# A change to a kernel

A Trainium2 kernel in raw Bass. Each change is traced through the code before it is run; then its result is given, and at the end why.

## The inputs

From the reference program:

~~~python
kernel_name = 'mk_gnn_preln_d2_gnn_r32_f0a046'
~~~

The reference program's inputs, by name, type and shape:

~~~text
x: float32 [3125, 128]
src: int32 [53125]
dst: int32 [53125]
L0_gnn_enc_w1: float32 [128, 128]
L0_gnn_enc_b1: float32 [128]
L0_gnn_enc_w2: float32 [128, 128]
L0_gnn_enc_b2: float32 [128]
L0_gnn_conv_w: float32 [5, 128, 128]
L0_gnn_gru_wih: float32 [384, 128]
L0_gnn_gru_whh: float32 [384, 128]
L0_gnn_gru_bih: float32 [384]
L0_gnn_gru_bhh: float32 [384]
L0_gnn_dec_w1: float32 [128, 128]
L0_gnn_dec_b1: float32 [128]
L0_gnn_dec_w2: float32 [128, 128]
L0_gnn_dec_b2: float32 [128]
L1_gnn_W1: float32 [256, 128]
L1_gnn_b1: float32 [256]
L1_gnn_W2: float32 [128, 256]
L1_gnn_b2: float32 [128]
~~~

## The kernel

This version passes the check below. Parts that the changes do not touch are left out, as marked.

~~~python
import concourse.bass as bass
from concourse import mybir
from contextlib import ExitStack
def gnn_kernel(nc, x, src, dst, enc_w1T, enc_b1, enc_w2T, enc_b2, conv_wT, gru_wihT, gru_whhT,
               gru_bih, gru_bhh, dec_w1T, dec_b1, dec_w2T, dec_b2, l1_w1T, l1_b1, l1_w2T, l1_b2, out):
    F32, F16, BF16, I32 = mybir.dt.float32, mybir.dt.float16, mybir.dt.bfloat16, mybir.dt.int32
    FP8 = mybir.dt.float8e3
    ALU, ACT, AX = mybir.AluOpType, mybir.ActivationFunctionType, mybir.AxisListType
    N, F = x.shape
    E = src.shape[0]
    L = conv_wT.shape[0]
    G = 3 * F
    HID = l1_w1T.shape[1]
    P = 128
    GP = 125
    PM = GP // 16 * 16
    T = N // GP
    assert T * GP == N and (N + P - 1) // P == T
    FT = N // P
    LR = N - FT * P
    rows = lambda t: min(P, N - t * P)
    NG = (N + 2 * P - 1) // (2 * P)
    FG = N // (2 * P)
    TL = 2 * NG
    rows2 = lambda u: min(P, (N - 2 * P * (u // 2) - u % 2 + 1) // 2)
    nodes = lambda u, n0=0: slice(2 * P * (u // 2) + u % 2 - n0, 2 * P * (u // 2) + u % 2 - n0 + 2 * rows2(u) - 1, 2)
    SC = FT * P + 64
# ... lines 28 to 52 left out
    TC = 4
    CH = [(t, min(TC, T - t)) for t in range(0, T, TC)]
    NC = len(CH)
    width = lambda c: min(TC * P, N - TC * P * c)
    CU = [(TC * c, min(TC, TL - TC * c)) for c in range(NC)]
    parts = lambda c: [(CU[c][0], CU[c][1], P)] if rows2(CU[c][0]) == P else [
        (u, 1, rows2(u)) for u in range(CU[c][0], CU[c][0] + CU[c][1])]
    NORMS = [(0, 4), (4, NC)]
    S0 = 64.0
# ... lines 62 to 67 stand in the diff
        def sb(name, shape, dt):
            return ctx.enter_context(nc.sbuf_tensor(name, shape, dt))
        def sem(name):
            return ctx.enter_context(nc.semaphore(name))
# ... lines 72 to 82 left out
        AT = sb("AT", [128, T * DP + 256 * NG - DP], FP8)
        CT = sb("CT", [128, NG * SC * 2], FP8)
        HT = sb("HT", [128, N], F32)
        H16 = sb("H16", [128, 2, TL, 2, F], F16)
# ... lines 87 to 98 stand in the diff
        nS = sb("nS", [128, TC * P], F32)
        bias = sb("bias", [128, 16], F32)
        dec1 = sb("dec1", [128, F], F32)
        dec2 = sb("dec2", [128, F], F32)
        dec2b = sb("dec2b", [128, F], F32)
        yS = sb("yS", [128, TC * F], F32)
        deg = sb("deg", [128, T], F32)
        dinv = sb("dinv", [128, T], F32)
        dinvs = sb("dinvs", [128, TL], F32)
        dinvU = sb("dinvU", [128, TL], F32)
        stat = sb("stat", [128, TC, 6], F32)
# ... lines 110 to 118 stand in the diff
        (B_R, B_Z, B_HN, B_IN, B_E1, B_E2, B_D1, B_L1) = range(8)
        PS = [ctx.enter_context(nc.psum_tensor(f"PS{i}", [128, 512], F32)) for i in range(8)]
# ... lines 121 to 168 left out
        onesL = late([128, 128], F32)
        dinvB = late([128, N], F32)
        U32 = late([P, TL, F], F32)
        OUT = late([P, TL, F], F32)
        V16 = H16[:, 0, :, :, :]
        Z16 = late([P, TL, 2 * F], F16).rearrange("p t (h f) -> p t h f", h=2)
# ... lines 175 to 193 left out
        AGG, RB, ZB, NB, IB, TB, CB = (0, 1), 2, 3, 4, 5, 6, 7
# ... lines 195 to 210 left out
        keys_ready = sem("keys_ready"); keys_transposed = sem("keys_transposed")
# ... lines 212 to 218 stand in the diff
        variances_ready = sem("variances_ready"); roots_ready = sem("roots_ready")
# ... lines 220 to 226 left out
        sum_ready = sem("sum_ready"); sum_copied = sem("sum_copied"); hidden_product = sem("hidden_product")
        reset_product = sem("reset_product"); update_product = sem("update_product")
        input_product = sem("input_product"); reset_gate = sem("reset_gate"); update_gate = sem("update_gate")
        new_gate = sem("new_gate"); reset_hidden = sem("reset_hidden"); new_input = sem("new_input")
        state_ready = sem("state_ready"); state_hi = sem("state_hi")
        state_lo = sem("state_lo")
# ... lines 233 to 243 stand in the diff
        sum2_copied = sem("sum2_copied"); sum2_transposed = sem("sum2_transposed")
        output_ready = sem("output_ready")
        check_ready = sem("check_ready"); check_summed = sem("check_summed"); flag_ready = sem("flag_ready")
# ... lines 247 to 250 left out
        gvariances_ready = sem("gvariances_ready"); groots_ready = sem("groots_ready")
# ... lines 252 to 268 left out
        def general_vector(dve):
            n = [0]
            def link(ins):
                n[0] += 1
                ins.then_inc(general_chain, 1)
                dve.wait_ge(general_chain, n[0])
            def norm(k):
# ... lines 276 to 278 left out
                nc.vector.tensor_scalar(mv[0:GP, 0:T, 1], mv[0:GP, 0:T, 1], 1e-5, None, ALU.add).then_inc(gvariances_ready, 1)
# ... lines 280 to 282 left out
            def edges(first, to, frm, fi, ti):
                with dve.Fori(0, T) as k:
                    dve.wait_ge(gedges_loaded, (first + k + 1) * 32)
                    dve.sem_inc(general_tick, 1)
                    with dve.Fori(0, EC) as i:
# ... lines 288 to 290 left out
                        else:
                            b = dve.value_load(ebuf[0:1, fi, bass.ds(i, 1)], min_val=0, max_val=N - 1)
                            ins = nc.vector.tensor_tensor(to[:, bass.ds(a, 1)], to[:, bass.ds(a, 1)],
# ... lines 294 to 466 left out
        def _(sp):
# ... lines 468 to 492 left out
            def columns(t):
                n = P if t < FT else 64
                sp.dma_start_transpose(out=CTP[:, :, t * P:t * P + n],
                                       in_=AT[0:n, t * DP:t * DP + 256 * NG].bitcast(BF16)).then_inc(columns_moved, 16)
# ... lines 497 to 499 left out
            for l in range(L - 1):
                for c in range(NC):
                    q, (t0, nt) = l * NC + c, CH[c]
                    if c < NC - 1:
                        sp.wait_ge(state_hi, q + 1)
                        sp.dma_start_transpose(out=H16[:, (l + 1) % 2, t0:t0 + nt, 0, :], in_=S16[:, 0, :]
                                               ).then_inc(state_moved[c], 16)
                        sp.wait_ge(state_lo, q + 1)
                        sp.dma_start_transpose(out=H16[:, (l + 1) % 2, t0:t0 + nt, 1, :], in_=S16[:, 1, :]
                                               ).then_inc(state_moved[c], 16)
                    else:
                        sp.wait_ge(state_lo, q + 1)
                        sp.dma_start_transpose(out=H16[:, (l + 1) % 2, t0:t0 + nt, 0, :], in_=tail16[:, :]
                                               ).then_inc(state_moved[c], 16)
                    if l == 0 and c == 5:
                        sp.wait_ge(sum_ready, NC)
# ... lines 516 to 519 left out
                    if c == 0 and 1 <= l:
                        sp.wait_ge(input_product, l * NC)
                        sp.dma_start(comb[:, (l + 1) % 2, :], comb_dram[l + 1, :, :]).then_inc(comb_loaded[(l + 1) % 2], 16)
            def node_pairs(c):
                if c < NC - 1:
                    u0, nu = CU[c]
                    return [((0, P), (u0, u0 + nu), (TC * P * c, TC * P * (c + 1)))]
                k = rows2(TL - 1)
                return [((0, k), (TL - 2, TL), (FT * P, FT * P + 2 * k)), ((k, k + 1), (TL - 2, TL - 1), (FT * P + 2 * k, N))]
            sp.wait_ge(sum_ready, (L - 1) * NC)
            sp.dma_start(X32[:, 0:FT, :].rearrange("p (g r) f -> p g r f", r=2),
                         x[0:FT * P, :].rearrange("(g i r) f -> i g r f", i=P, r=2)).then_inc(x_reloaded, 16)
# ... lines 532 to 541 stand in the diff
                    if c < NC - 1:
                        sp.dma_start(out[n0:n1, :].rearrange("(g i r) f -> i g r f", i=P, r=2),
                                     OUT[p0:p1, u0:u1, :].rearrange("p (g r) f -> p g r f", r=2)).then_inc(output_stored, 16)
# ... lines 545 to 548 left out
            sp.wait_ge(flag_ready, 1)
# ... lines 550 to 575 left out
        def _(pool):
            pool.memset(mhalf[:, :], -0.5).then_inc(mhalf_set, 1)
# ... lines 578 to 583 stand in the diff
                      allow_small_or_imprecise_dtypes=True).then_inc(window_starts, 1)
            pool.memset(row_len, float(NS)).then_inc(row_len_set, 1)
            pool.iota(wtop_p, [[-W * PW, KW]], base=int(TOP), channel_multiplier=-W,
                      allow_small_or_imprecise_dtypes=True).then_inc(window_starts, 1)
            pool.memset(ident[:, :], 0.0).then_inc(ident_set, 1)
            pool.wait_ge(ident_set, 1)
            pool.affine_select(out=ident[:, :], in_=ident[:, :], compare_op=ALU.not_equal, fill=1.0,
                               base=0, pattern=[[-1, 128]], channel_multiplier=1).then_inc(ident_set, 1)
# ... lines 592 to 604 left out
            pool.wait_ge(mhalf_set, 1)
# ... lines 606 to 612 stand in the diff
                    pool.tensor_scalar(X32[0:k, t, :], X32[0:k, t, :], mv[0:k, t, 0:1], lnsc[0:k, t:t + 1],
                                       ALU.subtract, ALU.mult).then_inc(tile_normalized, 1)
            for c, (t0, nt) in enumerate(CH):
                k = rows(t0)
# ... lines 617 to 619 left out
                pool.tensor_copy(H16[0:k, 0, t0:t0 + nt, 0, :],
                                 yS[0:k, 0:nt * F].rearrange("p (t f) -> p t f", t=nt)).then_inc(encoded_hi, 1)
                pool.wait_ge(encoded_hi, c + 1)
# ... lines 623 to 630 stand in the diff
                    last = pool.tensor_tensor(V16[0:k, u0:u0 + nu, 1, :], U32[0:k, u0:u0 + nu, :],
                                              V16[0:k, u0:u0 + nu, 0, :], ALU.subtract)
# ... lines 633 to 643 stand in the diff
                if c >= NC - 5:
                    low_half(c - NC + 6)
            low_half(NC - 1)
            pool.wait_ge(flag_ready, 1)
# ... lines 648 to 654 stand in the diff
        def _(dve):
            n = [0]
            def link(ins):
                n[0] += 1
                ins.then_inc(vector_chain, 1)
                dve.wait_ge(vector_chain, n[0])
# ... lines 661 to 679 left out
            def first_norm(c0, c1):
                for t0, nt in CH[c0:c1]:
                    norm_stats(t0, t0 + nt, rows)
                t0, t1 = CH[c0][0], CH[c1 - 1][0] + CH[c1 - 1][1]
                nc.vector.tensor_scalar(mv[0:P, t0:t1, 1], mv[0:P, t0:t1, 1], 1e-5, None, ALU.add).then_inc(variances_ready, 1)
# ... lines 685 to 692 left out
            link(nc.vector.scalar_tensor_tensor(pf, tf, -float(P), sr, ALU.mult, ALU.add))
            for k in range(KW):
                last = nc.vector.tensor_scalar(kf[:, k, :], ds[:, k, :], wstart1[:, k:k + 1], None, ALU.subtract)
            link(last)
# ... lines 697 to 704 stand in the diff
            for v, b in ((pT, 0), (kT, 2)):
                nc.vector.tensor_copy(v[:, 0:4 * PW], PS[b][0:SL, 0:4 * PW])
                last = nc.vector.tensor_copy(v[:, 4 * PW:KW * PW], PS[b + 1][0:SL, 0:(KW - 4) * PW])
            link(last)
# ... lines 709 to 740 left out
            def norm_scales(c):
                t0, nt = CU[c]
                dve.wait_ge(roots_ready, len(NORMS) + 1 + c + 1)
                sc = lnsc[0:P, t0:t0 + nt]
                link(nc.vector.scalar_tensor_tensor(sc, dinvU[0:P, t0:t0 + nt], S1, sc, ALU.mult, ALU.mult))
                nc.vector.scalar_tensor_tensor(lnb[0:P, t0:t0 + nt], mv[0:P, t0:t0 + nt, 0], -1.0, sc,
                                               ALU.mult, ALU.mult).then_inc(scales2_ready, 1)
            def degrees():
# ... lines 749 to 756 stand in the diff
                    nc.vector.tensor_copy(by_pair[0:64, :, r], got[:, 0:T:2])
                    last = nc.vector.tensor_copy(by_pair[64:128, 0:FG, r], got[:, 1:T:2])
                link(last)
                dve.sem_inc(scales_spread, 1)
                nc.vector.tensor_copy(by_pair[64:128, FG:NG, :], by_pair[64:128, 0:NG - FG, :])
                link(nc.vector.tensor_scalar(dinvs[0:P, 0:2 * FG], dinvU[0:P, 0:2 * FG], S0, None, ALU.mult))
# ... lines 763 to 770 stand in the diff
            def decoded_tail():
# ... lines 772 to 778 left out
                dve.wait_ge(input2_ready, TL)
                for u0, nu, k in [(0, 2 * FG, P)] + parts(NC - 1):
                    last = nc.vector.tensor_tensor(X32[0:k, u0:u0 + nu, :], X32[0:k, u0:u0 + nu, :],
                                                   l1b2[0:k, :].unsqueeze(1).to_broadcast([k, nu, F]), ALU.add)
                link(last)
                for c in range(NC + 2):
# ... lines 785 to 791 stand in the diff
                                                       dinvB[:, n0:n0 + w], ALU.mult, ALU.mult).then_inc(sum1_scaled, 1)
                    if c >= 2:
                        t0, nt = CU[c - 2]
# ... lines 795 to 800 left out
                        last.then_inc(projected_lo, 1)
                link(nc.vector.tensor_reduce(chk[0:P, 2:3], Z16[:, :, 0, :], AX.XY, ALU.max, apply_absolute_value=True))
                nc.vector.tensor_scalar(chk[0:P, 2:3], chk[0:P, 2:3], LIMIT * S0, None, ALU.is_gt).then_inc(check_ready, 1)
# ... lines 804 to 812 stand in the diff
                        k = rows2(t0 + j)
# ... lines 814 to 820 left out
            nc.vector.tensor_copy(bias[:, 3:4], bias[:, 11:12]).then_inc(gate_biases, 1)
# ... lines 822 to 825 left out
            for l in range(L):
                for c in range(NC + 2):
                    q = l * NC + c
                    if 1 <= c <= NC:
                        n0, w = CH[c - 1][0] * P, width(c - 1)
# ... lines 831 to 833 left out
                        nc.vector.scalar_tensor_tensor(rS[:, 0:w], PS[NB][:, 0:w], bias[:, B_HN:B_HN + 1],
                                                       rS[:, 0:w], ALU.add, ALU.mult).then_inc(reset_hidden, 1)
# ... lines 836 to 838 left out
                        dve.wait_ge(input_product, q)
                        nc.vector.tensor_tensor(rS[:, 0:w], PS[IB][:, 0:w], rS[:, 0:w], ALU.add).then_inc(new_input, 1)
                    if c >= 2 and l < L - 1:
                        n0, w = CH[c - 2][0] * P, width(c - 2)
# ... lines 843 to 847 left out
                    if 1 <= c <= NC:
                        n0, w = CH[c - 1][0] * P, width(c - 1)
# ... lines 850 to 857 left out
                    if l == L - 1 and c == 0:
# ... lines 859 to 864 stand in the diff
                        decoder_bias(c - 3)
# ... lines 866 to 871 left out
            dve.wait_ge(flag_ready, 1)
# ... lines 873 to 875 left out
        def _(pe):
# ... lines 877 to 885 left out
            pe.wait_ge(ident_set, 2)
# ... lines 887 to 942 left out
            def aggregate(bank, w, n0, l, ready=None, between=None):
                for t in range(T):
                    if between is not None and t % TC == 0:
                        between(t // TC)
                    if ready is not None and t % TC == 0:
                        pe.wait_ge(*ready(t // TC))
                    for h in range(2 if t < FT or l == 0 else 1):
                        last = nc.tensor.matmul(bank[:, 0:w], H16[:, l % 2, t, h, :], AT3[:, t, n0:n0 + w],
# ... lines 951 to 971 stand in the diff
                H = HT[:, n0:n0 + w]
                cl = comb[:, l % 2, :]
                pe.wait_ge(reset_gate, q) if q else pe.wait_ge(window_bank_free, NBT * len(GW) + 1)
                nc.tensor.matmul(PS[RB][:, 0:w], whh[:, 0:F], H, start=True, stop=False)
                pe.wait_ge(update_gate, q) if q else pe.wait_ge(window_bank_free, NBT * len(GW) + 2)
# ... lines 977 to 982 left out
                nc.tensor.matmul(PS[RB][:, 0:w], cl[:, 0:F], aggS[:, 0:w], start=False, stop=True).then_inc(reset_product, 1)
                nc.tensor.matmul(PS[ZB][:, 0:w], cl[:, F:2 * F], aggS[:, 0:w], start=False, stop=True).then_inc(update_product, 1)
                pe.wait_ge(new_input, q) if q else None
                nc.tensor.matmul(PS[IB][:, 0:w], cl[:, 2 * F:G], aggS[:, 0:w], start=True, stop=True).then_inc(input_product, 1)
            def decode1(c):
                n0, w = CH[c][0] * P, width(c)
# ... lines 989 to 991 left out
                nc.tensor.matmul(PS[TB][:, 0:w], dec1[:, :], HT[:, n0:n0 + w], start=True, stop=True).then_inc(dec1_product, 1)
            def decode2(c):
# ... lines 994 to 999 left out
                for j in range(nt):
                    last = nc.tensor.matmul(PS[CB][0:rows2(t0 + j), j * F:(j + 1) * F], HT[:, nodes(t0 + j)],
                                            dec2[:, :], start=True, stop=True)
                last.then_inc(dec2_product, 1)
# ... lines 1004 to 1012 stand in the diff
                        gates(l, (l + 1) * NC - 1, NC - 1)
# ... lines 1014 to 1016 left out
            def aggregate_part(q, g):
                pe.wait_ge(encoded_lo, g + 1)
                t0, nt = CH[g]
                n0, w = CH[q][0] * P, width(q)
# ... lines 1021 to 1024 left out
                if g == NC - 1:
                    last.then_inc(sum_ready, 1)
            for b in range(NBT):
                windows(b)
                if b < ENC:
                    encoder(*divmod(b, 4))
                if b in COMB:
# ... lines 1032 to 1038 stand in the diff
                    if AHEAD <= q:
                        n0, w = CH[c][0] * P, width(c)
                        if q >= 2:
                            pe.wait_ge(sum_copied, q - 1)
                        ready = between = None
                        if c == 0 and l >= 1:
                            ready = lambda g: (state_moved[g], (32 if g < NC - 1 else 16) * l)
                            between = last_chunks(l - 1)
                        aggregate(agg_bank(q), w, n0, l, ready=ready, between=between).then_inc(sum_ready, 1)
# ... lines 1048 to 1056 left out
            def last_decodes(g):
# ... lines 1058 to 1062 left out
                if g == 3:
                    decode1(NC - 1)
# ... lines 1065 to 1092 stand in the diff
                    nc.tensor.matmul(PS[RB + k][:, 0:w], w1[:, k * F:(k + 1) * F], aggS[:, 0:w],
                                     start=True, stop=True).then_inc(expand_product, 1)
            def project(c):
                u0, nu = CU[c]
                pe.wait_ge(expand_relu, 2 * (c + 1))
                if c >= 1:
                    pe.wait_ge(projected_lo, c)
# ... lines 1100 to 1106 left out
            def last_projections(g):
# ... lines 1108 to 1114 left out
            for c in range(NC):
                n0, w = CH[c][0] * P, width(c)
                if c >= 2:
                    pe.wait_ge(sum1_scaled, c - 1)
                if c == 1:
# ... lines 1120 to 1136 stand in the diff
                    if c < 2:
# ... lines 1138 to 1145 stand in the diff
                    if c >= 2:
                        pe.wait_ge(output_ready, c - 1)
                    for u in range(u0, u0 + nu):
# ... lines 1149 to 1151 left out
            pe.wait_ge(flag_ready, 1)
# ... lines 1153 to 1155 left out
        def _(act):
# ... lines 1157 to 1163 left out
            def degree(t):
# ... lines 1165 to 1169 left out
                ndeg[0] += 1
# ... lines 1171 to 1183 stand in the diff
                    act.wait_ge(sum_ready, L * NC)
                act.wait_ge(scales2_ready, c + 1)
                for t in range(t0, t0 + nt):
                    k = rows2(t)
                    nc.scalar.activation(U32[0:k, t, :], X32[0:k, t, :], ACT.Relu, bias=lnb[0:k, t:t + 1],
                                         scale=lnsc[0:k, t:t + 1]).then_inc(input2_ready, 1)
            def windows(b):
                for g in range(len(GW)):
# ... lines 1192 to 1195 left out
                    nc.scalar.activation(
                        AT3[0:P, :, w0 * W:(w0 + gw) * W].rearrange("p t (w d) -> p w t d", w=gw),
                        PS[WBANK[n % BANKS]][0:P, 0:gw * W * T].rearrange("p (w t d) -> p w t d", w=gw, t=T),
                        ACT.Copy, saturate=False).then_inc(window_bank_free, 1)
            def encoder(s, part):
# ... lines 1201 to 1206 left out
                if part == 1 and s >= 1:
                    n0, w = CH[s - 1][0] * P, width(s - 1)
# ... lines 1209 to 1245 left out
            for l in range(L):
                for c in range(NC + 2):
# ... lines 1248 to 1253 left out
                    if 1 <= c <= NC:
# ... lines 1255 to 1263 left out
                        nc.scalar.activation(zS[:, 0:w], PS[ZB][:, 0:w], ACT.Sigmoid, bias=bias[:, B_Z:B_Z + 1]
                                             ).then_inc(update_gate, 1)
                    if l == L - 1 and NC - 1 <= c <= NC:
                        second_input(2 * (c - NC + 1))
                    if c >= 2 and l < L - 1:
                        n0, wb = CH[c - 2][0] * P, width(c - 2)
                        act.wait_ge(state_ready, q - 1)
                        if c - 2 == NC - 1 and l >= 1:
                            act.wait_ge(state_moved[NC - 1], 16 * l)
                        elif 0 < c - 2 < NC - 1:
                            act.wait_ge(state_moved[c - 3], 32 * (l + 1))
                        elif c == 2 and l >= 1:
                            act.wait_ge(state_moved[NC - 2], 32 * l)
                        nc.scalar.activation(S16[:, 0, 0:wb] if c - 2 < NC - 1 else tail16[:, 0:LR], HT[:, n0:n0 + wb],
                                             ACT.Copy, scale=S0).then_inc(state_hi, 1)
# ... lines 1279 to 1284 left out
                    if l == L - 1 and c >= 2:
                        n0, w = CH[c - 2][0] * P, width(c - 2)
                        act.wait_ge(dec1_product, c - 1)
                        nc.scalar.activation(HT[:, n0:n0 + w], PS[TB][:, 0:w], ACT.Relu, bias=bias[:, B_D1:B_D1 + 1]
# ... lines 1289 to 1304 stand in the diff
                    for k in range(HID // F):
# ... lines 1306 to 1308 left out
                        nc.scalar.activation((rS, zS)[k][:, 0:w], PS[RB + k][:, 0:w], ACT.Relu,
                                             bias=bias[:, B_L1 + k:B_L1 + k + 1]).then_inc(expand_relu, 1)
# ... lines 1311 to 1317 stand in the diff
                                                    scale=dinvs[0:k, t0 + j:t0 + j + 1])
                    last.then_inc(projected_hi, 1)
            for c in range(NC):
                w = width(c)
                act.wait_ge(sum2_ready, c + 1)
# ... lines 1323 to 1326 left out
            act.wait_ge(flag_ready, 1)
            with act.If(act.value_load(flag[0:1, 0:1], min_val=0, max_val=1000) > 0):
                general_scalar(act)
_IN = ['x', 'src', 'dst', 'enc_w1T', 'enc_b1', 'enc_w2T', 'enc_b2', 'conv_wT', 'gru_wihT', 'gru_whhT',
# ... lines 1331 to 1350 left out
def kernel(**inputs):
# ... lines 1352 to 1357 left out
    args = [nc.dram_tensor(f"in_{n}", arrays[n].shape, mybir.dt.from_np(arrays[n].dtype),
                           kind="ExternalInput").ap() for n in _IN]
# ... lines 1360 to 1363 left out
~~~

## The check

Each version is built for the chip and then run in the instruction-level simulator with its race detector on. The run must end, and the outputs must be finite and agree with the reference within bounds. A version can fail by a data race, a semaphore race, a deadlock, NaN or inf, wrong values, a read of memory that it has not written, or a refusal by the build. The simulator fills memory that was never written with NaN and refuses most reads of bytes that still belong to an earlier tile.

## Change 1, to the kernel above

~~~diff
--- before.py
+++ after.py
@@ -62,6 +62,7 @@
     S1 = 1024.0
     src_t, dst_t = src.tensor, dst.tensor
     table = nc.dram_tensor("edge_table", (TR, 2 * SL), I32, kind="Internal").ap()
+    scale_dram = nc.dram_tensor("scale_scratch", (T, 128), F32, kind="Internal").ap()
     comb_dram = nc.dram_tensor("comb_scratch", (L, F, G), F32, kind="Internal").ap()
     ctx = ExitStack()
     with ctx:
@@ -87,12 +88,19 @@
         AT3 = AT[:, 0:T * DP].rearrange("p (t d) -> p t d", t=T)
         CT2 = CT[:, :].rearrange("p (g s r) -> p g s r", g=NG, r=2)
         CTP = CT[:, :].bitcast(BF16).rearrange("p (g s) -> p g s", g=NG)
-        junk = sb("junk", [128, N], FP8)
-        tail16 = sb("tail16", [128, 128], F16)
+        CTL = sb("CTL", [128, SC], FP8)
+        junk = CTL[:, 0:N]
+        tail16 = H16[:, 0, TL - 1, 0, :]
+        VP = sb("VP", [128, F], F16)
+        ZP = sb("ZP", [128, F], F16)
         ident = sb("ident", [128, 128], F32)
-        ident16 = sb("ident16", [128, 128], F16)
         comb = sb("comb", [128, 2, G], F32)
         whh = sb("whh", [128, G], F32)
+        assert L % 2 == 1
+        diag = comb[:, 1, 0:256].bitcast(BF16).rearrange("p (s r) -> p s r", r=2)
+        full_own = H16[:, 0, TL - 1, :, :].rearrange("p h f -> p (h f)").bitcast(FP8).rearrange("p (s r) -> p s r", r=2)
+        over = sb("over", [128, NG], F32)
+        dinvT = comb[0:T, 1, 256:384]
         aggS = sb("aggS", [128, TC * P], F32)
         rS = sb("rS", [128, TC * P], F32)
         zS = sb("zS", [128, TC * P], F32)
@@ -110,9 +118,9 @@
         mv = sb("mv", [128, TL, 2], F32)
         lnsc = sb("lnsc", [128, TL], F32)
         chk = sb("chk", [128, 4], F32)
-        flag_f = sb("flag_f", [1, 4], F32)
+        flag_f = sb("flag_f", [1, 5], F32)
         flag = sb("flag", [1, 1], I32)
-        mhalf = sb("mhalf", [128, TL], F32)
+        mhalf = sb("mhalf", [128, 1], F32)
         lnb = sb("lnb", [128, TL], F32)
         X32 = H16[:, 1, :, :, :].rearrange("p t h f -> p (t h f)").bitcast(F32).rearrange("p (t f) -> p t f", t=TL)
         S16 = yS[:, :].bitcast(F16).rearrange("p (h n) -> p h n", h=2)
@@ -212,7 +220,7 @@
         keys_copied = sem("keys_copied"); onehot_iotas = sem("onehot_iotas")
         onehots_ready = sem("onehots_ready"); windows_counted = sem("windows_counted")
         window_bank_free = sem("window_bank_free")
-        ident_set = sem("ident_set"); ident16_set = sem("ident16_set"); gate_biases = sem("gate_biases")
+        ident_set = sem("ident_set"); gate_biases = sem("gate_biases")
         mhalf_set = sem("mhalf_set"); weights_loaded = sem("weights_loaded")
         weights2_loaded = sem("weights2_loaded"); x_loaded = sem("x_loaded"); x_reloaded = sem("x_reloaded")
         late_ones_set = sem("late_ones_set")
@@ -233,11 +241,13 @@
         degree_summed = sem("degree_summed"); small_set = sem("small_set")
         tail_doubled = sem("tail_doubled"); tail_cleared = sem("tail_cleared"); columns_moved = sem("columns_moved")
         scales_permuted = sem("scales_permuted"); scales_spread = sem("scales_spread")
+        diag_set = sem("diag_set"); loops_added = sem("loops_added"); last_pairs_packed = sem("last_pairs_packed")
+        packs_cleared = sem("packs_cleared"); input2_packed = sem("input2_packed"); projected_packed = sem("projected_packed")
+        scales_turned = sem("scales_turned"); scales_stored = sem("scales_stored"); scales_broadcast = sem("scales_broadcast")
         state_moved = [sem(f"state_moved{c}") for c in range(NC)]
         dec1_product = sem("dec1_product"); dec1_relu = sem("dec1_relu"); dec2_product = sem("dec2_product")
         dec2_biased = sem("dec2_biased"); sigmoid_ready = sem("sigmoid_ready")
         input2_ready = sem("input2_ready"); input2_hi = sem("input2_hi"); input2_lo = sem("input2_lo")
-        scales_product = sem("scales_product"); scales_copied = sem("scales_copied")
         sum1_ready = sem("sum1_ready"); sum1_scaled = sem("sum1_scaled"); expand_product = sem("expand_product")
         expand_relu = sem("expand_relu"); project_product = sem("project_product")
         projected_hi = sem("projected_hi"); projected_lo = sem("projected_lo"); sum2_ready = sem("sum2_ready")
@@ -532,10 +542,26 @@
             for (p0, p1), (u0, u1), (n0, n1) in node_pairs(NC - 1):
                 sp.dma_start(X32[p0:p1, u0:u1, :], x[n0:n1, :].rearrange("(i r) f -> i r f", r=u1 - u0)
                              ).then_inc(x_reloaded, 16)
+            def packed(tile, halves, done):
+                for r in range(2):
+                    k = rows2(TL - 2 + r)
+                    for h in range(2):
+                        sp.dma_start(tile[64 * r + 32 * h:64 * r + 32 * h + k, :], halves[0:k, TL - 2 + r, h, :]
+                                     ).then_inc(done, 16)
+            sp.wait_ge(scales_turned, 1)
+            sp.dma_start(scale_dram[:, :], dinvT[:, :]).then_inc(scales_stored, 16)
+            sp.wait_ge(scales_stored, 16)
             sp.wait_ge(sum_ready, L * NC)
+            sp.dma_start(dinvB, scale_dram.rearrange("a b -> (a b)")[0:N].unsqueeze(0).to_broadcast([128, N])
+                         ).then_inc(scales_broadcast, 16)
             sp.dma_start(w1, l1_w1T).then_inc(weights2_loaded, 16)
             sp.dma_start(w2, l1_w2T).then_inc(weights2_loaded, 16)
             sp.dma_start(l1b2, l1_b2.to_broadcast([128, F])).then_inc(weights2_loaded, 16)
+            sp.wait_ge(packs_cleared, 2)
+            sp.wait_ge(input2_lo, NC)
+            packed(VP, V16, input2_packed)
+            sp.wait_ge(projected_lo, NC)
+            packed(ZP, Z16, projected_packed)
             for c in range(NC):
                 sp.wait_ge(output_ready, c + 1)
                 for (p0, p1), (u0, u1), (n0, n1) in node_pairs(c):
@@ -578,6 +604,8 @@
             pool.memset(mv[:, :, :], 1.0).then_inc(small_set, 1)
             pool.memset(deg[:, :], 0.0).then_inc(small_set, 1)
             pool.memset(tail16[:, :], 0.0).then_inc(small_set, 1)
+            pool.memset(VP[:, :], 0.0).then_inc(packs_cleared, 1)
+            pool.memset(ZP[:, :], 0.0).then_inc(packs_cleared, 1)
             pool.memset(H16[:, 0, FT, :, :], 0.0).then_inc(tail_cleared, 1)
             pool.memset(AT[:, T * DP:T * DP + 256 * NG - DP], 0.0).then_inc(small_set, 1)
             pool.iota(wtop, [[-W, KW * PW]], base=int(TOP), channel_multiplier=0,
@@ -606,7 +634,7 @@
             for n, (c0, c1) in enumerate(NORMS):
                 t0, t1 = CH[c0][0], CH[c1 - 1][0] + CH[c1 - 1][1]
                 pool.wait_ge(variances_ready, n + 1)
-                pool.tensor_tensor(lnsc[0:P, t0:t1], mv[0:P, t0:t1, 1], mhalf[0:P, t0:t1], ALU.pow).then_inc(roots_ready, 1)
+                pool.tensor_tensor(lnsc[0:P, t0:t1], mv[0:P, t0:t1, 1], mhalf[:, 0:1].to_broadcast([P, t1 - t0]), ALU.pow).then_inc(roots_ready, 1)
                 pool.wait_ge(roots_ready, n + 1)
                 for t in range(t0, t1):
                     k = rows(t)
@@ -623,8 +651,14 @@
                 pool.tensor_tensor(H16[0:k, 0, t0:t0 + nt, 1, :],
                                    yS[0:k, 0:nt * F].rearrange("p (t f) -> p t f", t=nt),
                                    H16[0:k, 0, t0:t0 + nt, 0, :], ALU.subtract).then_inc(encoded_lo, 1)
+            pool.wait_ge(input_product, (L - 1) * NC)
+            pool.memset(over[:, :], 0.0).then_inc(diag_set, 1)
+            pool.memset(diag[:, :, :], 0.0).then_inc(diag_set, 1)
+            pool.wait_ge(diag_set, 2)
+            pool.affine_select(out=diag[:, :, :], in_=diag[:, :, :], compare_op=ALU.not_equal, fill=1.0,
+                               base=0, pattern=[[-1, 2 * P], [1, 2]], channel_multiplier=2).then_inc(diag_set, 1)
             pool.wait_ge(variances_ready, len(NORMS) + 1)
-            pool.tensor_tensor(dinv[0:P, :], deg[0:P, :], mhalf[0:P, 0:T], ALU.pow).then_inc(roots_ready, 1)
+            pool.tensor_tensor(dinv[0:P, :], deg[0:P, :], mhalf[:, 0:1].to_broadcast([P, T]), ALU.pow).then_inc(roots_ready, 1)
             def low_half(c):
                 pool.wait_ge(input2_hi, c + 1)
                 for u0, nu, k in parts(c):
@@ -633,11 +667,10 @@
                 last.then_inc(input2_lo, 1)
             for c, (t0, nt) in enumerate(CU):
                 pool.wait_ge(variances_ready, len(NORMS) + 2 + c)
-                pool.tensor_tensor(lnsc[0:P, t0:t0 + nt], mv[0:P, t0:t0 + nt, 1], mhalf[0:P, 0:nt], ALU.pow
+                pool.tensor_tensor(lnsc[0:P, t0:t0 + nt], mv[0:P, t0:t0 + nt, 1], mhalf[:, 0:1].to_broadcast([P, nt]), ALU.pow
                                    ).then_inc(roots_ready, 1)
                 if c == NC - 5:
                     pool.wait_ge(sum_ready, L * NC)
-                    pool.memset(V16[:, TL - 2:TL, :, :], 0.0).then_inc(late_ones_set, 1)
                     pool.memset(Z16[:, TL - 2:TL, :, :], 0.0).then_inc(late_ones_set, 1)
                     pool.memset(onesL, 1.0).then_inc(late_ones_set, 1)
                     low_half(0)
@@ -648,7 +681,7 @@
             with pool.If(pool.value_load(flag[0:1, 0:1], min_val=0, max_val=1000) > 0):
                 for k in range(2):
                     pool.wait_ge(gvariances_ready, k + 1)
-                    pool.tensor_tensor(lnsc[0:GP, 0:T], mv[0:GP, 0:T, 1], mhalf[0:GP, 0:T], ALU.pow).then_inc(groots_ready, 1)
+                    pool.tensor_tensor(lnsc[0:GP, 0:T], mv[0:GP, 0:T, 1], mhalf[0:GP, :].to_broadcast([GP, T]), ALU.pow).then_inc(groots_ready, 1)
                 pool.wait_ge(gdegrees, 1)
                 pool.tensor_tensor(gD, gD, mhalf[:, 0:1].to_broadcast([128, N]), ALU.pow).then_inc(gdegree_roots, 1)
         @block.vector
@@ -697,8 +730,6 @@
             link(nc.vector.scalar_tensor_tensor(tf, tf, float(W), kf, ALU.mult, ALU.add))
             link(nc.vector.scalar_tensor_tensor(tf, kf, 1.0, tf, ALU.is_ge, ALU.mult))
             nc.vector.scalar_tensor_tensor(kf, kf, float(W), tf, ALU.is_le, ALU.mult).then_inc(keys_ready, 1)
-            dve.wait_ge(ident_set, 2)
-            nc.vector.tensor_copy(ident16[:, :], ident[:, :]).then_inc(ident16_set, 1)
             for cs in NORMS[1:]:
                 first_norm(*cs)
             dve.wait_ge(keys_transposed, 1)
@@ -749,8 +780,21 @@
                 dve.wait_ge(degree_summed, T)
                 link(nc.vector.tensor_reduce(chk[0:P, 0:1], deg[0:P, :], AX.X, ALU.add))
                 nc.vector.tensor_scalar(deg[0:P, :], deg[0:P, :], 1.0, 1.0, ALU.add, ALU.max).then_inc(variances_ready, 1)
+            def added_loops(g):
+                if g == FG:
+                    dve.wait_ge(columns_moved, 16 * T)
+                    dve.wait_ge(diag_set, 3)
+                    dve.wait_ge(state_moved[NC - 1], 16 * (L - 1))
+                k, w = (P, 2 * P) if g < FG else (32, 64)
+                own = CT2[0:k, g, 2 * P * g:2 * P * g + w, :]
+                link(nc.vector.scalar_tensor_tensor(full_own[0:k, 0:w, :], own, 14.5, diag[0:k, 0:w, :], ALU.is_gt, ALU.mult,
+                                                    accum_out=over[0:k, g:g + 1], saturate=False))
+                nc.vector.tensor_tensor(own, own, diag[0:k, 0:w, :], ALU.add, saturate=False).then_inc(loops_added, 1)
+            def checked_loops():
+                link(nc.vector.tensor_reduce(chk[0:P, 3:4], over[:, :], AX.X, ALU.add))
             def permuted_scales():
                 dve.wait_ge(scales_permuted, 1)
+                nc.vector.tensor_copy(dinvT[:, :], PS[CB][0:T, 2 * T:2 * T + 128]).then_inc(scales_turned, 1)
                 by_pair = dinvU[:, :].rearrange("p (g r) -> p g r", r=2)
                 for r in range(2):
                     got = PS[CB][0:64, r * T:(r + 1) * T]
@@ -763,8 +807,6 @@
                 link(nc.vector.tensor_scalar(dinvs[0:P, 2 * FG:TL], dinvU[0:P, 2 * FG:TL], S0, None, ALU.mult))
             def high_half(c):
                 dve.wait_ge(input2_ready, CU[c][0] + CU[c][1])
-                if c == NC - 1:
-                    dve.wait_ge(late_ones_set, 1)
                 for u0, nu, k in parts(c):
                     last = nc.vector.tensor_copy(V16[0:k, u0:u0 + nu, 0, :], U32[0:k, u0:u0 + nu, :])
                 last.then_inc(input2_hi, 1)
@@ -785,7 +827,7 @@
                     if c < NC:
                         n0, w = CH[c][0] * P, width(c)
                         dve.wait_ge(sum1_ready, c + 1)
-                        dve.wait_ge(scales_copied, c + 1)
+                        dve.wait_ge(scales_broadcast, 16)
                         if c >= 1:
                             dve.wait_ge(expand_product, 2 * c)
                         nc.vector.scalar_tensor_tensor(aggS[:, 0:w], PS[AGG[(c + 1) % 2]][:, 0:w], 1.0 / S1,
@@ -804,9 +846,9 @@
                 dve.wait_ge(check_summed, 1)
                 nc.vector.tensor_scalar(flag_f[:, 0:1], PS[RB][0:1, 0:1], float(E), None, ALU.not_equal)
                 nc.vector.tensor_copy(flag_f[:, 1:2], PS[RB][0:1, 1:2])
-                link(nc.vector.tensor_copy(flag_f[:, 2:3], PS[RB][0:1, 2:3]))
-                link(nc.vector.tensor_reduce(flag_f[:, 3:4], flag_f[:, 0:3], AX.X, ALU.add))
-                nc.vector.tensor_copy(flag[:, :], flag_f[:, 3:4]).then_inc(flag_ready, 1)
+                link(nc.vector.tensor_copy(flag_f[:, 2:4], PS[RB][0:1, 2:4]))
+                link(nc.vector.tensor_reduce(flag_f[:, 4:5], flag_f[:, 0:4], AX.X, ALU.add))
+                nc.vector.tensor_copy(flag[:, :], flag_f[:, 4:5]).then_inc(flag_ready, 1)
                 for c, (t0, nt) in enumerate(CU):
                     dve.wait_ge(sum2_transposed, c + 1)
                     for j in range(nt):
@@ -859,6 +901,11 @@
                         degrees()
                     if l == L - 1 and c == 1:
                         permuted_scales()
+                    if l == L - 1 and c < NC:
+                        for g in ((FG, 0), (1, 2), (3, 4), (5, 6), (7, 8), (9, 10), (11,))[c]:
+                            added_loops(g)
+                        if c == NC - 1:
+                            checked_loops()
                     if l == L - 1 and c >= 3:
                         if NC - 1 <= c <= NC:
                             high_half(c - NC + 2)
@@ -951,21 +998,17 @@
                                                 start=(t == 0 and h == 0),
                                                 stop=(t == T - 1 and (h == 1 or l > 0)))
                 return last
-            def aggregate2(bank, w, n0, halves, c, ready=None, between=None):
-                for u in range(TL):
+            def aggregate2(bank, w, n0, halves, packed, ready=None, between=None):
+                for u in range(0, 2 * FG):
                     if between is not None and u % TC == 0:
                         between(u // TC)
                     if ready is not None and u % TC == 0:
                         pe.wait_ge(*ready(u // TC))
                     for h in range(2):
-                        nc.tensor.matmul(bank[:, 0:w], halves[:, u, h, :], CT2[:, u // 2, n0:n0 + w, u % 2],
-                                         start=(u == 0 and h == 0), stop=False)
-                u0, nu = CU[c]
-                for u in range(u0, u0 + nu):
-                    k = rows2(u)
-                    for h in range(2):
-                        last = nc.tensor.matmul(bank[:, nodes(u, n0)], halves[0:k, u, h, :], ident16[0:k, 0:k],
-                                                start=False, stop=(u == u0 + nu - 1 and h == 1))
+                        last = nc.tensor.matmul(bank[:, 0:w], halves[:, u, h, :], CT2[:, u // 2, n0:n0 + w, u % 2],
+                                                start=(u == 0 and h == 0), stop=False)
+                if packed is not None:
+                    last = nc.tensor.matmul(bank[:, 0:w], packed[:, :], CTL[:, n0:n0 + w], start=False, stop=True)
                 return last
             def gates(l, q, c):
                 n0, w = CH[c][0] * P, width(c)
@@ -1004,9 +1047,9 @@
             def permute_scales():
                 pe.wait_ge(roots_ready, len(NORMS) + 1)
                 for r in range(2):
-                    last = nc.tensor.matmul(PS[CB][0:64, r * T:(r + 1) * T], ident[:, r:128:2], dinv[:, :],
+                    nc.tensor.matmul(PS[CB][0:64, r * T:(r + 1) * T], ident[:, r:128:2], dinv[:, :],
                                             start=True, stop=True)
-                last.then_inc(scales_permuted, 1)
+                nc.tensor.transpose(PS[CB][0:T, 2 * T:2 * T + 128], dinv[:, :], ident[:, :]).then_inc(scales_permuted, 1)
             def last_chunks(l):
                 def step(g):
                     if g == 2:
@@ -1032,7 +1075,6 @@
                     combine(COMB.index(b))
                 if b in PART:
                     aggregate_part(*PART[b])
-            pe.wait_ge(ident16_set, 1)
             for l in range(L):
                 for c in range(NC):
                     q = l * NC + c
@@ -1065,28 +1107,12 @@
                     decode2(NC - 2)
                 if g == 4:
                     decode2(NC - 1)
-                if g >= 2:
-                    for c in range(2 * g - 4, min(2 * g - 2, NC)):
-                        column_scales(c)
-            def column_scales(c):
-                t0, nt = CH[c]
-                if c == 0:
-                    pe.wait_ge(roots_ready, len(NORMS) + 1)
-                    pe.wait_ge(update_gate, L * NC)
-                if c >= 2:
-                    pe.wait_ge(scales_copied, c - 1)
-                k = rows(t0)
-                for j in range(nt):
-                    last = nc.tensor.matmul(PS[RB + c % 2][:, j * P:j * P + k],
-                                            dinv[0:k, t0 + j:t0 + j + 1].to_broadcast([k, 128]),
-                                            ident[0:k, 0:k], start=True, stop=True)
-                last.then_inc(scales_product, 1)
             def expand(c):
                 w = width(c)
                 pe.wait_ge(sum1_scaled, c + 1)
                 if c == 0:
                     pe.wait_ge(weights2_loaded, 48)
-                    pe.wait_ge(scales_copied, NC)
+                    pe.wait_ge(update_gate, L * NC)
                 else:
                     pe.wait_ge(expand_relu, 2 * c)
                 for k in range(HID // F):
@@ -1120,17 +1146,27 @@
                     pe.wait_ge(sum_copied, L * NC)
                 if c == 0:
                     pe.wait_ge(columns_moved, 16 * T)
-                aggregate2(PS[AGG[(c + 1) % 2]], w, n0, V16, c, ready=(lambda g: (input2_lo, g + 1)) if c == 0 else None,
-                          between=last_decodes if c == 0 else None).then_inc(sum1_ready, 1)
+                    pe.wait_ge(loops_added, NG)
+                def first_sum_ends(g):
+                    if g == 3:
+                        pe.wait_ge(input2_packed, 64)
+                        pe.wait_ge(last_pairs_packed, 4 * NC)
+                        nc.tensor.matmul(PS[AGG[1]][:, :], VP[:, :], CTL[:, 0:TC * P], start=False, stop=True
+                                         ).then_inc(sum1_ready, 1)
+                last = aggregate2(PS[AGG[(c + 1) % 2]], w, n0, V16, VP if c else None,
+                                  ready=(lambda g: (input2_lo, g + 1)) if c == 0 else None,
+                                  between={0: last_decodes, 1: first_sum_ends}.get(c))
+                if c >= 1:
+                    last.then_inc(sum1_ready, 1)
                 if c >= 1:
                     expand(c - 1)
                 if c >= 2:
                     project(c - 2)
             for c in range(NC + 1):
                 if c == 2:
-                    pe.wait_ge(late_ones_set, 3)
+                    pe.wait_ge(late_ones_set, 2)
                     pe.wait_ge(check_ready, 1)
-                    nc.tensor.matmul(PS[RB][0:1, 0:3], onesL[:, 0:1], chk[:, 0:3], start=True, stop=True
+                    nc.tensor.matmul(PS[RB][0:1, 0:4], onesL[:, 0:1], chk[:, 0:4], start=True, stop=True
                                      ).then_inc(check_summed, 1)
                 if c < NC:
                     n0, w = CH[c][0] * P, width(c)
@@ -1138,8 +1174,16 @@
                         pe.wait_ge(sum1_scaled, NC - 1 + c)
                     else:
                         pe.wait_ge(sum2_copied, c - 1)
-                    aggregate2(PS[AGG[c % 2]], w, n0, Z16, c, ready=(lambda g: (projected_lo, g + 1)) if c == 0 else None,
-                              between=last_projections if c == 0 else None).then_inc(sum2_ready, 1)
+                    def first_sum_ends(g):
+                        if g == 3:
+                            pe.wait_ge(projected_packed, 64)
+                            nc.tensor.matmul(PS[AGG[0]][:, :], ZP[:, :], CTL[:, 0:TC * P], start=False, stop=True
+                                             ).then_inc(sum2_ready, 1)
+                    last = aggregate2(PS[AGG[c % 2]], w, n0, Z16, ZP if c else None,
+                                      ready=(lambda g: (projected_lo, g + 1)) if c == 0 else None,
+                                      between={0: last_projections, 1: first_sum_ends}.get(c))
+                    if c >= 1:
+                        last.then_inc(sum2_ready, 1)
                 if c >= 1:
                     u0, nu = CU[c - 1]
                     pe.wait_ge(sum2_copied, c)
@@ -1171,13 +1215,12 @@
                 k = rows(t)
                 nc.scalar.activation(junk[0:k, :], AT3[0:k, t, 0:N], ACT.Copy, saturate=False,
                                      accum_out=deg[0:k, t:t + 1]).then_inc(degree_summed, 1)
-            def column_scales(c):
-                t0, nt = CH[c]
-                act.wait_ge(scales_product, c + 1)
-                if c == 0:
-                    act.wait_ge(sum_ready, L * NC)
-                nc.scalar.activation(dinvB[:, t0 * P:t0 * P + width(c)], PS[RB + c % 2][:, 0:width(c)], ACT.Copy
-                                     ).then_inc(scales_copied, 1)
+            def last_pairs(c):
+                s = slice(TC * P * c, TC * P * c + width(c))
+                act.wait_ge(loops_added, 1)
+                for k in range(4):
+                    nc.scalar.activation(CTL[32 * k:32 * k + 32, s], CT2[0:32, FG, s, k // 2], ACT.Copy, saturate=False
+                                         ).then_inc(last_pairs_packed, 1)
             def second_input(c):
                 t0, nt = CU[c]
                 if c == 0:
@@ -1289,16 +1332,13 @@
                                              ).then_inc(dec1_relu, 1)
                     if l == L - 1 and c >= 3:
                         decode_sig(c - 3)
+                    if l == L - 1 and 1 <= c <= NC:
+                        last_pairs(c - 1)
                     if l == L - 1 and c >= NC:
                         second_input(3 + c - NC)
-                        for k in range(2 * (c - NC), 2 * (c - NC) + 2):
-                            column_scales(k)
             decode_sig(NC - 1)
             second_input(5)
-            column_scales(4)
-            column_scales(5)
             second_input(6)
-            column_scales(6)
             for c in range(1, NC + 2):
                 if c <= NC:
                     w = width(c - 1)
@@ -1311,7 +1351,7 @@
                 if c >= 1 and c <= NC:
                     t0, nt = CU[c - 1]
                     act.wait_ge(project_product, c)
-                    act.wait_ge(late_ones_set, 2)
+                    act.wait_ge(late_ones_set, 1)
                     for j in range(nt):
                         k = rows2(t0 + j)
                         last = nc.scalar.activation(Z16[0:k, t0 + j, 0, :], PS[IB][0:k, j * F:j * F + F], ACT.Copy,
~~~

### Trace

**Step 1, hunks in order.**
- 62: DRAM `scale_dram` (T,128).
- 87: `CTL` [128,SC] FP8 with `junk` as a view; `tail16` moves into `H16[:,0,TL-1,0,:]`; `VP`, `ZP`, `over` are new; `ident16` goes; `diag` and `dinvT` sit in `comb[:,1]`; `full_own` is a view of `H16[:,0,TL-1]`.
- 110: `flag_f` has 5 columns, `mhalf` one.
- 212, 233: semaphores.
- 532: SP stores and broadcasts scales, and packs VP and ZP.
- 578, 606, 623, 633, 648: Pool memsets, `mhalf` broadcasts, `diag` built, V16 tail memset dropped.
- 697, 749, 763, 785, 804, 859: Vector adds loops into CT2, copies `dinvT`, sums four checks.
- 951, 1004, 1032, 1065, 1120, 1138: PE `aggregate2` takes a packed tail; first sums end inside the next sum; `column_scales` goes.
- 1171, 1289, 1311: Act `last_pairs` replaces `column_scales`; `late_ones_set` counts drop.

**Step 2, sizes.** The tuple has seven entries, so NC=7; its numbers give FG=12, NG=13. `x[0:FT*P]` splits into pairs, so FT=24, T=25, N=3125. Then TL=26, SC=3136, LR=53, rows2(24)=27, rows2(25)=26. SBUF: CTL adds about 11 bytes over `junk`, VP+ZP add 512 and `tail16`+`ident16` remove 512; `over` adds 52 and `mhalf` loses 100. Growth is negligible. `comb[:,1,0:256]` holds 1024 bytes, 512 bf16, shape [256,2]. `full_own` is 512 bytes of fp8, also [256,2]. `dinvT` uses 256:384 of 384.

**Step 3, does the diagonal hit the right elements?** The select value is 2p - s + r, so 1.0 lands at s=2p+r. Row (g,p,r) of CT2 is node 256g+2p+r, and `own` starts at column 256g. For g=12, k=32 and w=64, columns 3072:3136 fit SC. Ones past node 3124 fall in columns that no sum reads (the last w is 53). The removed `ident16` product added V16 once; a count one larger does the same. A count of 15 or more goes into `over`, then `chk` column 3, then the flag through `chk[:, 0:4]` and `flag_f[:, 0:4]`.

**Step 4, is comb slot 1 free for `diag` and `dinvT`?** L is odd, so the last layer reads slot 0. Pool waits `input_product, (L-1)*NC`; that increment is on the last comb read of every earlier chunk, and the Trainium skill's page on TensorE says matmuls complete in order. The last SP reload, at l=L-2, goes to slot 0. `dinvT` is written after `scales_permuted`, which follows `roots_ready` len(NORMS)+1, which Pool issues after the same wait. Both closed.

**Step 5, the moved `tail16`.** Layer aggregates read t from 0 to 24; index 25 is outside them. The encoder's last tile is t=24, and the tail clear is index FT=24. Act rewrites only columns 0:53 and Vector only 64:117, so the zeros from `pool.memset(tail16...)` persist in the rest. The first `full_own` write comes after `state_moved[NC - 1], 16 * (L - 1)`, all the tail transposes. V16's index 25 is written by `high_half(6)` on Vector, after the loops, and the low half by Pool after `input2_hi`. Early views in left-out lines cannot be checked.

**Step 6, can Vector stall at l=L-1, c=0?** It waits for `columns_moved`, `diag_set` 3 and the tail transposes. The transposes depend on states that Vector finished at l=L-2, c=8. Pool's `diag` needs gates that PE ran in `last_chunks`, also before that point. `degrees()` comes first in Vector's order and does not need `diag`. Act waits `loops_added, 1` at c=1, after Vector's c=0. No cycle in the printed lines.

**Step 7, Vector hazards.** The comparison reads `own`, is linked, then the add writes `own` in place elementwise. Next trip's `full_own` write follows a link. The loops run over g = 12,0,1,...,11, thirteen increments, meeting `loops_added, NG`. `over` rows 32:128 of column 12 are zero from Pool's memset. `checked_loops` reads `over` after the last link.

**Step 8, CTL.** `degree` writes `junk`, the same bytes. `last_pairs` follows `loops_added`, and Vector gave that after `degree_summed, T`; both writers are Act. Copies k=0,1 take r=0 and k=2,3 take r=1, to partitions 32k. Seven calls of four give 28 = 4*NC. CT2 group 12 was already complete at the first `loops_added`, as FG comes first. `packed` puts (r,h) at 64r+32h: 0, 32, 64, 96 with 27, 27, 26, 26 rows, matching; the remaining rows are memset zero, ordered by `packs_cleared, 2`. Four DMAs give 64, the full total waited for.

**Step 9, the split accumulation.** c=0 writes AGG[1] with stop False; c=1 opens its group in AGG[0], so its start clears another bank. At g=3 (u=12) the VP product adds to AGG[1] over 512 columns and gives `sum1_ready` 1; c=1's end gives 2. c=2 reuses AGG[1] after `sum1_scaled, 1`. The second sum does the same with AGG[0] and ZP, and `sum2_copied, 1` comes after that end. SP's pack of VP needs `input2_lo` 7, which depends on no sum result; its pack of ZP needs `projected_lo` 7, before any output. Chunk 6 is still projected inside `last_projections`; `between` now reaches g=5 rather than 6. If its left-out lines acted only at g=6 this would hang; that is not visible.

**Step 10, scales.** The transpose gives [25,128] at columns 50:178 of CB, inside the bank, and flat index 128t+p is the node. The `dinvT` copy precedes the link and `scales_spread`. SP waits `scales_stored, 16` before reading DRAM back. Does `dinvB`'s DMA overrun AT readers? `sum_ready, L*NC` follows gates that need Vector's `new_input` from l=L-1, c=1, which came after Vector's `degree_summed` and `columns_moved` waits. Ordered. Vector waits `scales_broadcast, 16`.

**Step 11, removed waits.** `expand(0)` now waits `update_gate, L*NC`; Act reads RB before ZB in that trip, so both banks are free. Act's `late_ones_set, 1` is the Z16 memset, Pool's first; PE's 2 includes `onesL`. The V16 tail rows beyond k are no longer read, as `packed` stops at k. `mhalf[:, 0:1].to_broadcast` has the form already used for `gD`.

**Step 12, weighing.** No fault found. The riskiest access is the late VP/CTL product into AGG[1], closed by `pe.wait_ge(input2_packed, 64)` and `pe.wait_ge(last_pairs_packed, 4 * NC)`. What remains is the unseen `last_projections`, unseen aliases, and whether the builder takes `accum_out` with fp8 output. The forecast is a pass.

Verdict before the run: it passes the check (chance of passing: 80 in 100).

### Result

The version passed the check. It also gave the right result on a Trainium2 chip.

## Why change 1 passed

A near version failed with a data race:

~~~text
RaceCondition: Serialization hazard (Pool instruction with Q7 core 2 writing SBUF partitions 32-47 then Pool instruction with Q7 core 0 writing SBUF partitions 32-47): the earlier instruction is Pool instruction #73 and engine Pool is only synchronized with Pool instructions through #72 when the current instruction issues; two Q7 cores both reading, or both writing, the same 16 SBUF partitions at the same time can corrupt data and hang the Pool engine (seen on trn2 hardware). Make the Pool engine wait for the earlier instruction's completion before it issues the current one.
Earlier instruction:
[cut]
~~~

From that version to this one (the hunks that bear on the fault; 10 others are left out):

~~~diff
--- before.py
+++ after.py
@@ -658,9 +659,5 @@
                                base=0, pattern=[[-1, 2 * P], [1, 2]], channel_multiplier=2).then_inc(diag_set, 1)
             pool.wait_ge(variances_ready, len(NORMS) + 1)
-            pool.tensor_tensor(dinv[0:P, :], deg[0:P, :], mhalf[0:P, 0:T], ALU.pow).then_inc(roots_ready, 1)
-            pool.wait_ge(loops_added, 1)
-            for k in range(4):
-                pool.tensor_copy(CTL[32 * k:32 * k + 32, :], CT2[0:32, FG, :, k // 2], saturate=False
-                                 ).then_inc(last_pairs_packed, 1)
+            pool.tensor_tensor(dinv[0:P, :], deg[0:P, :], mhalf[:, 0:1].to_broadcast([P, T]), ALU.pow).then_inc(roots_ready, 1)
             def low_half(c):
                 pool.wait_ge(input2_hi, c + 1)
@@ -1204,4 +1216,10 @@
                 nc.scalar.activation(junk[0:k, :], AT3[0:k, t, 0:N], ACT.Copy, saturate=False,
                                      accum_out=deg[0:k, t:t + 1]).then_inc(degree_summed, 1)
+            def last_pairs(c):
+                s = slice(TC * P * c, TC * P * c + width(c))
+                act.wait_ge(loops_added, 1)
+                for k in range(4):
+                    nc.scalar.activation(CTL[32 * k:32 * k + 32, s], CT2[0:32, FG, s, k // 2], ACT.Copy, saturate=False
+                                         ).then_inc(last_pairs_packed, 1)
             def second_input(c):
                 t0, nt = CU[c]
@@ -1315,4 +1333,6 @@
                     if l == L - 1 and c >= 3:
                         decode_sig(c - 3)
+                    if l == L - 1 and 1 <= c <= NC:
+                        last_pairs(c - 1)
                     if l == L - 1 and c >= NC:
                         second_input(3 + c - NC)
~~~

The easiest break is the packing of CT2's last pair group into `CTL`, because it shifts partitions: `CT2[0:32, FG, s, k // 2]` goes to `CTL[32 * k:32 * k + 32, s]`.

In the near version Pool did this with four `pool.tensor_copy` calls. Q7 cores count from the operand's start partition, so the copy with k=1 writes partitions 32-47 with core 0. A Pool write starting at partition 0 covers them with core 2. That pair of cores and partitions is the message's. Its #73 is likely the `dinv[0:P, :]` power just before: `loops_added` follows `diag_set, 3`, so it orders Pool only through the `affine_select`, likely #72. The message supplies the rule: Pool must wait for the earlier instruction's completion before another core writes the same 16 partitions.

The passing version issues the copies as `nc.scalar.activation(CTL[32 * k:32 * k + 32, s], ...)`. No shifted Pool operand remains among the printed Pool instructions. Data order holds through `act.wait_ge(loops_added, 1)`, with group FG first in Vector's loop, and `pe.wait_ge(last_pairs_packed, 4 * NC)`, 28 increments. The AGG[1] group stays intact because the next sum's start falls in AGG[0], and the VP product precedes `sum1_ready`.

The trace in hindsight. The forecast was right. Steps 8 and 9 carry it: they close CTL's order, the 28 increments and the split accumulation. The trace never asks which Q7 core writes which partitions, the hazard that the near run shows; Step 8 has the Act copies and their partitions but not why the engine matters. Step 9's `last_projections`, step 10's order for the bytes under `dinvB`, step 11's order of the RB and ZB reads and step 5's early views rested on left-out lines. The result settles that the build takes `accum_out` with the fp8 output, and that neither a hang at `last_projections` nor a harmful early alias showed in this run.

To carry over. When Pool copies between partition ranges with different starts, count the Q7 cores from each operand's start and look for a completion wait after any earlier Pool instruction on the same 16 partitions; when such a copy moves to another engine, recheck its data waits.
